# A change to a kernel

A Trainium2 kernel in raw Bass. Each change is traced through the code before it is run; then its result is given, and at the end why.

## The inputs

From the reference program:

~~~python
kernel_name = 'mk_conv_attn_hybrid_d4_conv_nchw512_r4_b388df'
~~~

The reference program's inputs, by name, type and shape:

~~~text
x: float32 [16, 128, 16, 16]
L0_conv_wq_r: float32 [128]
L0_conv_wv_r: float32 [64, 128]
L0_conv_w_up: float32 [128, 64]
L0_conv_wq_l: float32 [64, 128]
L0_conv_wv_l: float32 [64, 128]
L1_conv_W_fc: float32 [384, 128]
L1_conv_b_fc: float32 [384]
L1_conv_W_last: float32 [128, 128]
L1_conv_b_last: float32 [128]
L2_attn_Wq: float32 [128, 128]
L2_attn_Wk: float32 [128, 128]
L2_attn_Wv: float32 [128, 128]
L2_attn_Wo: float32 [128, 128]
L2_ffn_gate_weight: float32 [16, 128]
L2_ffn_w1: float32 [16, 512, 128]
L2_ffn_w2: float32 [16, 128, 512]
L3_attn_Wq: float32 [128, 128]
L3_attn_Wk: float32 [128, 128]
L3_attn_Wv: float32 [128, 128]
L3_attn_Wo: float32 [128, 128]
L3_attn_bo: float32 [128]
L3_ffn_Ws: float32 [128, 8]
L3_ffn_bs: float32 [8]
L3_ffn_W1: float32 [8, 128, 512]
L3_ffn_b1: float32 [8, 512]
L3_ffn_W2: float32 [8, 512, 128]
L3_ffn_b2: float32 [8, 128]
~~~

## The kernel

This version passes the check below. Parts that the changes do not touch are left out, as marked.

~~~python
import concourse.bass as bass
from concourse import mybir
from contextlib import ExitStack, contextmanager
FP32 = mybir.dt.float32
FP32R = mybir.dt.float32r
BF16 = mybir.dt.bfloat16
INT32 = mybir.dt.int32
UINT32 = mybir.dt.uint32
ALU = mybir.AluOpType
ACT = mybir.ActivationFunctionType
AX = mybir.AxisListType
C = 128
IMAGES, N = 16, 256
TOKENS = IMAGES * N
TILES = TOKENS // 128
H, D = 8, 16
# ... lines 17 to 19 left out
F = 512
# ... lines 21 to 24 left out
MASKED = -1e30
# ... lines 26 to 30 left out
def stage(nc, name):
    taken = []
    with ExitStack() as ctx:
        def sb(n, shape, dt=FP32):
            return ctx.enter_context(nc.sbuf_tensor(f"{name}_{n}", shape, dt))
        def sem(n):
            taken.append(ctx.enter_context(nc.semaphore(f"{name}_{n}")))
            return taken[-1]
        yield sb, sem
        with nc.Block() as block:
            @block.gpsimd
            def _(pool):
                for s in taken:
                    pool.sem_clear(s)
# ... lines 45 to 51 left out
def spatial_gate(nc, x, x_in, w, xf, tokens, consts, ps):
    with stage(nc, "gate") as (sb, sem):
# ... lines 54 to 56 left out
        mean, dev, square, spread, rstd, peak, total, pooled, gate, summed, vw, halves = (
            small[:, i, :] for i in range(12))
        group_mean = sb("group_mean", [128, IMAGES])
        prob = sb("prob", [128, 2, 2, N])
        weighted = sb("weighted", [128, 2, 2, N])
        wq_wide = sb("wq_wide", [128, 128])
        v_wide = sb("v_wide", [128, 4, 128])
        turned = sb("turned", [128, 3, 128])
# ... lines 65 to 83 left out
        prob_ready = sem("prob_ready")
# ... lines 85 to 97 left out
        tokens_ready = sem("tokens_ready")
        chained = sem("chained")
        with nc.Block() as block:
# ... lines 101 to 131 left out
                nc.tensor.transpose(ps[0:C2, 4, 0:IMAGES], q_small[:], consts["ident"][0:IMAGES, 0:IMAGES])\
# ... lines 133 to 194 left out
            def _(pool):
# ... lines 196 to 201 left out
                for m in range(IMAGES // 2):
# ... lines 203 to 206 left out
                    nc.gpsimd.tensor_tensor(out[:, m % 2, :], gated[:, m % 2].rearrange("p a n -> p (a n)"),
                                            x[:, 2 * m:2 * m + 2, :].rearrange("p b n -> p (b n)"),
                                            ALU.add).then_inc(out_ready, 1)
            @block.vector
            def _(dve):
# ... lines 212 to 216 left out
                nc.vector.tensor_copy(wq_wide[:], w["wq_r"][:, 0:1].to_broadcast([128, 128])).then_inc(weights_ready, 1)
# ... lines 218 to 221 left out
                last.then_inc(stats_ready, 1)
# ... lines 223 to 227 left out
                last.then_inc(mean_ready, 1)
# ... lines 229 to 238 left out
                nc.vector.tensor_tensor(spread, spread, square, ALU.add).then_inc(spread_ready, 1)
                dve.wait_ge(grouped, 2)
                nc.vector.tensor_scalar(dev, ps[:, 0, 0:IMAGES], 1.0 / N, GN_EPS, ALU.mult,
                                        ALU.add).then_inc(var_ready, 1)
                dve.wait_ge(std_ready, 1)
                link(nc.vector.reciprocal(rstd, square))
                for b in range(IMAGES):
                    nc.vector.tensor_scalar(xn[:, b, :], x[:, b, :], group_mean[:, b:b + 1], rstd[:, b:b + 1],
                                            ALU.subtract, ALU.mult).then_inc(xn_ready, 1)
                for m in range(IMAGES // 2 + 2):
                    if m < IMAGES // 2:
                        dve.wait_ge(logits_ready, m + 1)
                        nc.vector.tensor_reduce(out=peak[:, 2 * m:2 * m + 2],
                                                in_=ps[:, 1 + m % 2, :].rearrange("p (b n) -> p b n", b=2),
                                                axis=AX.X, op=ALU.max, negate=True).then_inc(peak_ready, 1)
                    if m >= 2:
                        dve.wait_ge(weighted_ready, m - 1)
                        nc.vector.tensor_reduce(out=pooled[:, 2 * m - 4:2 * m - 2], in_=weighted[:, (m - 2) % 2],
                                                axis=AX.X, op=ALU.add).then_inc(pooled_part, 1)
                dve.wait_ge(prob_ready, IMAGES // 2)
                dve.wait_ge(pooled_part, IMAGES // 2)
                link(nc.vector.reciprocal(peak, total))
                nc.vector.tensor_tensor(pooled, pooled, peak, ALU.mult).then_inc(pooled_ready, 1)
# ... lines 262 to 265 left out
                nc.vector.tensor_tensor(summed, summed, gate, ALU.mult).then_inc(small_on_dve, 1)
                dve.wait_ge(small_on_pe, 3)
                nc.vector.tensor_reduce(out=q_one[:, 0:1], in_=ps[0:IMAGES, 3, 0:C2], axis=AX.X, op=ALU.max,
                                        negate=True).then_inc(small_on_dve, 1)
                dve.wait_ge(small_on_act, 2)
                link(nc.vector.reciprocal(q_one[:, 2:3], q_one[:, 1:2]))
                nc.vector.tensor_scalar(q_small[:], q_exp[:], q_one[:, 2:3], None, ALU.mult).then_inc(small_on_dve, 1)
# ... lines 273 to 283 left out
                for m in range(IMAGES // 2):
# ... lines 285 to 287 left out
                    for a in range(2):
                        b = 2 * m + a
                        last = nc.vector.scalar_tensor_tensor(out=gated[:, m % 2, a, :], in0=xn[:, b, :],
                                                              scalar=gate[:, b:b + 1], in1=place[:, m % 2, a, :],
                                                              op0=ALU.mult, op1=ALU.mult)
                    last.then_inc(gated_ready, 1)
# ... lines 294 to 299 stand in the diff
              "linear": None}[mode]
    blocks = {"softmax": [(0, 0, 256, 0), (1, 0, 256, 256)], "window": [(0, 0, 192, 0), (1, 128, 128, 192)],
              "linear": [(0, 0, 256, 0), (1, 128, 128, 256)]}[mode]
    WIDE = sum(m for _, _, m, _ in blocks)
    ROOM = 384 if mode == "window" else WIDE
    LAG = 6
    with stage(nc, mode) as (sb, sem):
        xs = sb("xs", [128, 2, N])
        full = None if softmax else sb("full", [128, 2, N])
        high = sb("high", [128, 2, 2, N], FP32R)
        low = sb("low", [128, 2, 2, N], FP32R)
        stack = sb("stack", [128, 2, 8, N], FP32R)
        vaug = sb("vaug", [128, 2, 2, H, 32])
        prob = sb("prob", [128, H, ROOM])
        heads = sb("heads", [128, 2, 2, 128])
        recip = sb("recip", [128, 2, 2, 4])
        normed = sb("normed", [128, 2, 2, 4, 16])
        normedT = sb("normedT", [128, 2, 128])
        if softmax:
            negmax = sb("negmax", [128, 2, 2, 4])
            parts = sb("parts", [128, 2, 2, 2, 64], FP32R)
            maxT = sb("maxT", [128, 2, N], FP32R)
        xs_ready = [sem(f"xs_ready{u}") for u in range(2)]
        qk_projected = sem("qk_projected")
# ... lines 324 to 326 left out
        spread = sem("spread")
        query_stacks = sem("query_stacks")
        key_stacks = sem("key_stacks")
        v_projected = sem("v_projected")
        vaug_ready = sem("vaug_ready")
        zeros_set = sem("zeros_set")
        bias_added = sem("bias_added")
        scored = sem("scored")
        max_ready = sem("max_ready")
        high_max = sem("high_max")
        parts_ready = sem("parts_ready")
        max_turned = sem("max_turned")
        maxT_ready = sem("maxT_ready")
        key_scored = sem("key_scored")
        prob_ready = sem("prob_ready")
        causal_kept = sem("causal_kept")
        masked = sem("masked")
        weighted = sem("weighted")
        heads_ready = sem("heads_ready")
        heads_turned = sem("heads_turned")
        recip_ready = sem("recip_ready")
        normed_ready = sem("normed_ready")
        normed_turned = sem("normed_turned")
        normedT_ready = sem("normedT_ready")
        out_projected = sem("out_projected")
        tokens_ready = sem("tokens_ready")
        SCORE, KEY_SCORE, HEADS, MISC = 2, 4, 6, 7
        VALUES, OUTPUT = (MISC, MISC) if softmax else (2, 3)
# ... lines 355 to 385 left out
        def runs(n):
            return not isinstance(n, int) or 0 <= n < IMAGES
# ... lines 388 to 437 left out
                def project(n, u):
                    if after(n, 1):
                        pe.wait_ge(query_stacks, 2 * n)
                    for i in range(2):
                        mm = nc.tensor.matmul(ps[:, u, i * N:(i + 1) * N], w["qk"][:, i, :],
                                              src[:, bass.ds(n * N, N)],
                                              start=True, stop=True)
                    mm.then_inc(qk_projected, 1)
# ... lines 446 to 556 left out
                def turn_normed(n):
                    pe.wait_ge(normed_ready, 2 * n + 2)
                    for a in range(2):
                        mm = nc.tensor.transpose(ps[:, MISC, a * 128:(a + 1) * 128],
                                                 normed[:, a].rearrange("p g h d -> p (g h d)"), ident[:])
                    mm.then_inc(normed_turned, 1)
                def project_out(n):
                    pe.wait_ge(normedT_ready, n + 1)
                    if not softmax and after(n, 1):
                        pe.wait_ge(tokens_ready, n)
                    for a in range(2):
                        mm = nc.tensor.matmul(ps[:, OUTPUT, a * 128:(a + 1) * 128], normedT[:, a, :], w["o"][:],
                                              start=True, stop=True)
                    mm.then_inc(out_projected, 1)
# ... lines 571 to 630 left out
                def take_max(n, g):
                    act.wait_ge(max_turned, 2 * n + g + 1)
                    if after(n, 1):
                        act.wait_ge(key_scored, 8 * n + 4 * g - 4)
                    nc.scalar.activation(maxT[:, g, :], ps[:, SCORE + max_bank[g], 0:N],
                                         ACT.Copy).then_inc(maxT_ready, 1)
                def exponential(n, u, k):
                    act.wait_ge(key_scored, 8 * n + k + 1)
                    if after(n, 1):
                        act.wait_ge(weighted, 2 * n + k // 4 - 1)
                    nc.scalar.activation(prob[:, k, 0:WIDE], ps[:, KEY_SCORE + k % 2, 0:WIDE],
                                         ACT.Exp).then_inc(prob_ready, 1)
                def take_heads(n):
                    act.wait_ge(weighted, 2 * n + 2)
                    if after(n, 1):
                        act.wait_ge(heads_turned, n)
                    nc.scalar.activation(heads[:].rearrange("p g a n -> p (g a n)"), ps[:, HEADS, :],
                                         ACT.Copy).then_inc(heads_ready, 1)
                def take_normed(n):
                    act.wait_ge(normed_turned, n + 1)
                    if after(n, 1):
                        act.wait_ge(out_projected, n)
                    nc.scalar.activation(normedT[:].rearrange("p a n -> p (a n)"), ps[:, MISC, 0:N],
                                         ACT.Copy).then_inc(normedT_ready, 1)
# ... lines 655 to 775 left out
                def add_out(n):
                    dve.wait_ge(out_projected, n + 1)
                    if o_bias is not None and not after(n, 1):
                        dve.wait_ge(bias_added, TILES // 8)
                    at = tokens[:, bass.ds(2 * n, 2), :]
                    nc.vector.tensor_tensor(at, at, ps[:, OUTPUT, 0:N].rearrange("p (a c) -> p a c", a=2),
                                            ALU.add).then_inc(tokens_ready, 1)
# ... lines 783 to 810 left out
def layer_norm(nc, name, tokens, normed, xf, ident, ps, gate=None):
    CHUNK = 8 if gate is None else 4
# ... lines 813 to 817 left out
        turned_sb = sb("turned", [128, 2, CHUNK * 128]) if gate is not None else None
# ... lines 819 to 853 left out
                def normalise(c):
                    dve.wait_ge(scale_ready, c + 1)
                    for t in range(c * CHUNK, (c + 1) * CHUNK, 2):
                        last = nc.vector.tensor_scalar(normed[:, t, :], tokens[:, t, :], mean[:, t:t + 1],
                                                       rstd[:, t:t + 1], ALU.subtract, ALU.mult)
                    last.then_inc(dve_normed, 1)
# ... lines 860 to 939 left out
        first = sb("first", [128, TILES])
# ... lines 941 to 946 left out
        width = slots.shape[1]
# ... lines 948 to 962 left out
            def _(pe):
                pe.wait_ge(chosen_ready, 1)
                flat = select[:].rearrange("p t e -> p (t e)")
                nc.tensor.matmul(ps[:, 0, 0:TILES * experts], consts["before"][:], flat, start=True,
                                 stop=True).then_inc(counted, 1)
                nc.tensor.matmul(ps[:, 1, 0:TILES * experts], consts["ones"][:], flat, start=True,
                                 stop=True).then_inc(counted, 1)
                if beside:
                    beside_tensor(pe)
            @block.scalar
            def _(act):
                act.wait_ge(gap_ready, 1)
                if taken == 2:
                    nc.scalar.activation(first[:], first[:], ACT.Exp).then_inc(exp_ready, 1)
                else:
                    nc.scalar.activation(scratch[:].rearrange("p t e -> p (t e)"),
                                         scratch[:].rearrange("p t e -> p (t e)"), ACT.Exp).then_inc(exp_ready, 1)
                if beside:
                    beside_scalar(act)
            @block.sync
            def _(sp):
                sp.wait_ge(zero_set, 2 if width > C else 1)
                for i in range(tiles // 4):
                    sp.dma_start(slots[512 * i:512 * i + 512, :].rearrange("(a p) c -> p a c", p=128), zero[:])\
                        .then_inc(cleared, 16)
                sp.wait_ge(cleared, tiles // 4 * 16)
# ... lines 989 to 1104 left out
        at = s * 128 if isinstance(s, int) else sp.snap(s * 128)
# ... lines 1106 to 1135 left out
        mm = nc.tensor.matmul(ps[:, bank + r % 2, c * 128:(c + 1) * 128], own[:, r % ring, c * 128:(c + 1) * 128],
                              xT[:, r % 4, :], start=True, stop=True)
    mm.then_inc(up_done, 1)
def expert_sums(nc, slots, tile_expert, w1T, partial, consts, ps):
    with stage(nc, "sums") as (sb, sem):
# ... lines 1141 to 1145 left out
        turned, xT_ready, own_ready, up_done, hidden_ready, summed = (
            sem(n) for n in ("turned", "xT_ready", "own_ready", "up_done", "hidden_ready", "summed"))
        TURN, UP = 0, 2
# ... lines 1149 to 1152 left out
            def _(sp):
                load_slots(sp, slots, xs, loaded, turned, S2)
# ... lines 1155 to 1197 left out
def mix_means(nc, partial, tile_choice, w2, inverse, weight, tokens, consts, ps):
    PARTS = TILES * E2 // 128
    PER = 128 // E2
# ... lines 1201 to 1204 left out
        spread = sb("spread", [128, PER, C])
# ... lines 1206 to 1210 left out
        turned, weightT_ready, means_ready, means_turned, spread_ready, mixed, added, chained = (
            sem(n) for n in ("turned", "weightT_ready", "means_ready", "means_turned", "spread_ready", "mixed",
                             "added", "chained"))
# ... lines 1214 to 1222 left out
                    mm = nc.tensor.transpose(ps[0:S2, 1, c * 128:(c + 1) * 128], partial[:, :, c], consts["ident"][:])
# ... lines 1224 to 1247 left out
            def _(act):
                act.wait_ge(turned, 1)
                nc.scalar.activation(weightT[:].rearrange("p g t -> p (g t)"), ps[:, 0, :],
                                     ACT.Copy).then_inc(weightT_ready, 1)
                act.wait_ge(partial_turned, 1)
                nc.scalar.activation(partial_high[:], ps[0:S2, 1, :], ACT.Copy).then_inc(high_ready, 1)
# ... lines 1254 to 1282 left out
def expert_outputs(nc, slots, outputs, tile_expert, experts, b1_rows, consts, ps):
    with stage(nc, "expert") as (sb, sem):
# ... lines 1285 to 1289 left out
        before = sb("before", [128, 2, F])
# ... lines 1291 to 1296 left out
        turned, xT_ready, own_ready, up_done, before_ready, hidden_ready, down_done, y_ready = (
            sem(n) for n in ("turned", "xT_ready", "own_ready", "up_done", "before_ready", "hidden_ready",
                             "down_done", "y_ready"))
        TURN, UP, DOWN, BIAS = 0, 2, 4, 6
        def inside(s):
            return not isinstance(s, int) or s < S3
        with nc.Block() as block:
            @block.sync
            def _(sp):
                load_slots(sp, slots, xs, loaded, before_ready, S3)
# ... lines 1307 to 1330 left out
                nc.tensor.transpose(ps[:, BIAS, 0:E3 * FC], b1_rows[:], consts["ident"][0:E3 * FC, 0:E3 * FC])\
# ... lines 1332 to 1358 left out
            def _(dve):
# ... lines 1360 to 1372 left out
                def step(s, r):
# ... lines 1374 to 1383 left out
                    nc.vector.tensor_tensor(before[:, r % 2, :].rearrange("p (c n) -> p c n", c=FC),
                                            ps[:, UP + r % 2, :].rearrange("p (c n) -> p c n", c=FC),
                                            own[:, r, at_b1:at_b2, None]
                                            .to_broadcast([128, FC, 128]), ALU.add).then_inc(before_ready, 1)
# ... lines 1388 to 1392 left out
def add_outputs(nc, outputs, weight, tokens, gathered, out_dram, consts, ps):
    with stage(nc, "last") as (sb, sem):
        result = sb("result", [128, 8, 512])
        arrived = [sem(f"arrived{g}") for g in range(8)]
        scaled, added, turned, taken, stored = (sem(n) for n in ("scaled", "added", "turned", "taken", "stored"))
        with nc.Block() as block:
            @block.vector
            def _(dve):
                for g in range(8):
                    at = slice(4 * g, 4 * g + 4)
                    dve.wait_ge(arrived[g], 16)
                    nc.vector.tensor_tensor(gathered[:, at, :], gathered[:, at, :],
                                            weight[:, at, None].to_broadcast([128, 4, C]), ALU.mult).then_inc(scaled, 1)
                    dve.wait_ge(scaled, g + 1)
                    nc.vector.tensor_tensor(tokens[:, at, :], tokens[:, at, :], gathered[:, at, :],
                                            ALU.add).then_inc(added, 1)
            @block.tensor
            def _(pe):
                for g in range(8):
                    pe.wait_ge(added, g + 1)
                    if g >= 2:
                        pe.wait_ge(taken, g - 1)
                    for a in range(4):
                        mm = nc.tensor.transpose(ps[:, g % 2, a * 128:(a + 1) * 128], tokens[:, 4 * g + a, :],
                                                 consts["ident"][:])
                    mm.then_inc(turned, 1)
            @block.scalar
            def _(act):
                for g in range(8):
                    act.wait_ge(turned, g + 1)
                    nc.scalar.activation(result[:, g, :], ps[:, g % 2, :], ACT.Copy).then_inc(taken, 1)
# ... lines 1424 to 1436 left out
def build(nc, a, out):
    with ExitStack() as ctx:
        def sb(name, shape, dt=FP32, into=ctx):
            return into.enter_context(nc.sbuf_tensor(name, shape, dt))
        def sem(name):
            return ctx.enter_context(nc.semaphore(name))
        ps = ctx.enter_context(nc.psum_tensor("ps", [128, 8, 512], FP32))
        tokens = sb("tokens", [128, TILES, C])
        xf = sb("xf", [128, TOKENS])
        rows = sb("rows", [128, TILES, C + 1])
        normed = rows[:, :, 0:C]
        const_all = sb("const_all", [128, sum(width for width in CONSTS.values())])
        consts, at = {}, 0
        for k, width in CONSTS.items():
            consts[k] = const_all[:, at:at + width]
# ... lines 1452 to 1458 stand in the diff
        w = {k: sb(f"w_{k}", shape) for k, (_, shape) in first.items()}
        wqk = [sb(f"wqk{i}", [C, 2, 128]) for i in range(3)]
        wv = [sb(f"wv{i}", [C, 128]) for i in range(3)]
        wo = [sb(f"wo{i}", [128, C]) for i in range(3)]
        q_bias = sb("q_bias", [128, 2])
        v_bias = sb("v_bias", [128, 128])
        o_bias = sb("o_bias", [128, 2, C])
# ... lines 1466 to 1468 left out
        position = sb("position", [128, K2, TILES], UINT32)
# ... lines 1470 to 1475 left out
        slots = nc.dram_tensor("slots", (S2 * 128, C), FP32, kind="Internal").ap()
# ... lines 1477 to 1482 left out
        experts2 = ctx.enter_context(ExitStack())
        w1_raw = sb("w1_raw", [128, E2 * FC, C], into=experts2)
        w2 = sb("w2", [128, E2, F], into=experts2)
        first_input = ctx.enter_context(ExitStack())
# ... lines 1487 to 1497 stand in the diff
            fc_bias = sb("fc_bias", [1, 3 * 128], into=prep)
            fcT = sb("fcT", [C, 3 * 128], into=prep)
            wide_bias = sb("wide_bias", [1, 2 * 128], into=prep)
            turned, copied, biased = sem("turned"), sem("copied"), sem("biased")
            with nc.Block() as block:
                @block.sync
                def _(sp):
                    sp.dma_start(const_all[:], a["const_all"]).then_inc(consts_in, 16)
                    sp.dma_start(const_prep[:], a["const_prep"]).then_inc(raw_in, 16)
                    for k, (source, _) in first.items():
# ... lines 1508 to 1530 left out
                    sp.wait_ge(consts_in, 16 * (1 + len(first)))
                    sp.wait_ge(raw_in, 16 * 17)
                @block.tensor
                def _(pe):
                    pe.wait_ge(consts_in, 16 * (1 + len(first)))
                    pe.wait_ge(raw_in, 16 * 17)
                    for t in range(3):
                        nc.tensor.transpose(ps[:, 0, t * 128:(t + 1) * 128], raw_fc[:, t, :], consts["ident"][:])
                    for i in range(4):
                        nc.tensor.transpose(ps[:, 1, i * 128:(i + 1) * 128], raw[:, i, :], consts["ident"][:])
                    nc.tensor.transpose(ps[:, 2, 0:128], raw[:, 4, :], consts["ident"][:])
                    nc.tensor.transpose(ps[:, 3, 0:E2], raw_gate[:], consts["ident"][0:E2, 0:E2]).then_inc(turned, 1)
# ... lines 1543 to 1549 left out
                    mm.then_inc(turned, 1)
                @block.vector
                def _(dve):
                    dve.wait_ge(turned, 1)
# ... lines 1554 to 1560 stand in the diff
                    nc.vector.tensor_copy(wo[1][:], ps[:, 2, 0:128])
                    nc.vector.tensor_copy(gate2[:], ps[:, 3, 0:E2])
                    dve.wait_ge(copied, 1)
                    fc = fcT[:].rearrange("p (h t d) -> p t h d", h=H, t=3)
                    bias = fc_bias[:].rearrange("p (h t d) -> p t h d", h=H, t=3)
                    scale = float(D) ** -0.5
                    nc.vector.tensor_scalar(wqk[0][:, 0, :].rearrange("p (h d) -> p h d", h=H), fc[:, 0], scale,
                                            None, ALU.mult)
                    nc.vector.tensor_copy(wqk[0][:, 1, :].rearrange("p (h d) -> p h d", h=H), fc[:, 1])
                    nc.vector.tensor_copy(wv[0][:].rearrange("p (h d) -> p h d", h=H), fc[:, 2])
                    nc.vector.tensor_scalar(wqk[1][:, 0, :], ps[:, 1, 128:256], scale, None, ALU.mult)
                    nc.vector.tensor_copy(wqk[1][:, 1, :], ps[:, 1, 256:384])
                    nc.vector.tensor_scalar(wide_bias[:, 0:128].rearrange("p (h d) -> p h d", h=H), bias[:, 0], scale,
                                            None, ALU.mult)
                    nc.vector.tensor_copy(wide_bias[:, 128:256].rearrange("p (h d) -> p h d", h=H), bias[:, 1])\
# ... lines 1576 to 1591 stand in the diff
            route(nc, "route2", E2, K2, S2, None, consts, normed, slots, position, tile_expert, weight2, inverse,
                  tile_choice, ps, beside=turn_experts(nc, w1_raw, w1T, experts_in, ident, ps))
            expert_sums(nc, slots, tile_expert, w1T, partial, consts, ps)
            mix_means(nc, partial, tile_choice, w2, inverse, weight2, tokens, consts, ps)
# ... lines 1596 to 1598 left out
        with nc.Block() as block:
            @block.sync
            def _(sp):
                sp.dma_start(experts3[:, :, 0:F], a["L3_ffn_W1"].rearrange("e d f -> d e f")).then_inc(last_in, 16)
                for k in range(FC):
                    at = F + k * C
# ... lines 1605 to 1619 left out
            def _(sp):
                sp.wait_ge(last_in, 16 * (FC + 3))
        expert_outputs(nc, slots3, outputs, tile_expert, experts3, b1_rows, consts, ps)
        add_outputs(nc, outputs, weight3, tokens, normed, out, consts, ps)
def constants():
# ... lines 1625 to 1627 left out
    by_query = [row + 128 * i - column for i in range(2)]
    by_key = [column - (row + 128 * i) for i in range(2)]
    def blocks(first, second):
# ... lines 1631 to 1633 left out
    p3, column3 = np.arange(128)[:, None, None], np.arange(128)[None, None]
    pair = np.arange(4)[None, :, None]
    same = (p3 // 16 == 2 * pair + column3 // 64) & (p3 % 16 == column3 % 16)
    time = column3 % 64 // 16
    spread = np.stack([same & (time % 2 == 0), same & (time % 2 == 1),
                       same & (time // 2 == 0), same & (time // 2 == 1)], 1)
    arrays = {
        "ident": np.eye(128, dtype=np.float32),
        "group": (p // GROUP == p.T // GROUP).astype(np.float32) / GROUP,
        "before": (p < p.T).astype(np.float32),
        "ones": np.ones((128, 128), np.float32),
# ... lines 1645 to 1658 stand in the diff
    import concourse.bacc as bacc
    from concourse.bass_utils import run_bass_kernel_spmd
    nc = bacc.Bacc("TRN2", target_bir_lowering=False, num_devices=1)
    given = {k: np.ascontiguousarray(v) for k, v in inputs.items()}
    given.update({f"const_{k}": v for k, v in constants().items()})
    arrays, tensors = {}, {}
    for name, value in given.items():
        arrays[f"in_{name}"] = value
        tensors[name] = nc.dram_tensor(f"in_{name}", value.shape, mybir.dt.from_np(value.dtype),
# ... lines 1668 to 1672 left out
~~~

## The check

Each version is built for the chip and then run in the instruction-level simulator with its race detector on. The run must end, and the outputs must be finite and agree with the reference within bounds. A version can fail by a data race, a semaphore race, a deadlock, NaN or inf, wrong values, a read of memory that it has not written, or a refusal by the build. The simulator fills memory that was never written with NaN and refuses most reads of bytes that still belong to an earlier tile. The race detector takes semaphore waits and drains, with what follows from them, as order. Queue order serves between TensorE's matmuls and transposes, except in the row-tile case below; on another engine it does not order a compute instruction's write after an earlier compute instruction's read, whatever the distance. It also counts as data races, when nothing orders them, two engines on one PSUM bank and 32-partition quadrant, reads included; two matmuls from different row tiles of one tiling mode into one bank and quadrant; and two Pool instructions in which different Q7 cores both read or both write the same 16 partitions, the cores being counted from each operand's start partition. A wait on an engine's compute instruction covers its earlier compute instructions. Most reads of SBUF or PSUM bytes last written under another tensor's name are refused, padding included.

## Change 1, to the kernel above

~~~diff
--- before.py
+++ after.py
@@ -294,6 +294,375 @@
                     for b in (2 * m + 4, 2 * m + 5):
                         if b < IMAGES:
                             widen(b)
+def attend(nc, mode, src, tokens, w, consts, q_bias, key_scale, v_bias, o_bias, pick, window_mask, ps):
+    ident = consts["ident"]
+    windowed = mode == "window"
+    pieces = [(0, 0, 128, 0), (1, 64, 192, 128)] if windowed else [(0, 0, 256, 0), (1, 0, 256, 256)]
+    blocks = [(0, 0, 192, 0), (1, 128, 128, 192)] if windowed else [(0, 0, 256, 0), (1, 0, 256, 256)]
+    WIDE = sum(m for _, _, m, _ in blocks)
+    ROOM = 384 if windowed else WIDE
+    LAG = 5
+    SLOTS = 4 * IMAGES
+    SCORE, KEY_SCORE, PROJECT, HEADS, TURN, MISC = 0, 2, 4, 5, 6, 7
+    with stage(nc, mode) as (sb, sem):
+        query = sb("query", [128, 3, N])
+        key = sb("key", [128, 3, 2, N])
+        negmax = sb("negmax", [128, 2, 2, 4, 2])
+        parts = sb("parts", [128, 2, 128], FP32R)
+        maxT = sb("maxT", [128, 2, N], FP32R)
+        vaug = sb("vaug", [128, 2, 2, 2, 4, 32])
+        prob = sb("prob", [128, 4, 2, ROOM])
+        heads = sb("heads", [128, 2, 2, 128])
+        recip = sb("recip", [128, 16])
+        normed = sb("normed", [128, 2, 128])
+        normedT = sb("normedT", [128, 2, 128])
+        zeros_set = sem("zeros_set")
+        bias_added = sem("bias_added")
+        qk_projected = sem("qk_projected")
+        query_ready = sem("query_ready")
+        even_ready = sem("even_ready")
+        odd_ready = sem("odd_ready")
+        v_projected = sem("v_projected")
+        vaug_ready = sem("vaug_ready")
+        scored = sem("scored")
+        max_ready = sem("max_ready")
+        high_max = sem("high_max")
+        parts_ready = sem("parts_ready")
+        max_turned = sem("max_turned")
+        maxT_ready = sem("maxT_ready")
+        key_scored = sem("key_scored")
+        prob_ready = sem("prob_ready")
+        causal_kept = sem("causal_kept")
+        masked = sem("masked")
+        weighted = sem("weighted")
+        heads_ready = sem("heads_ready")
+        heads_turned = sem("heads_turned")
+        recip_ready = sem("recip_ready")
+        normed_ready = sem("normed_ready")
+        normed_turned = sem("normed_turned")
+        normedT_ready = sem("normedT_ready")
+        out_projected = sem("out_projected")
+        tokens_ready = sem("tokens_ready")
+        def runs(n):
+            return 0 <= n < IMAGES
+        def tiles(m):
+            return (2 * (m % 2), 2 * (m % 2) + 1), m // 2
+        with nc.Block() as block:
+            @block.gpsimd
+            def _(pool):
+                nc.gpsimd.memset(parts[:].bitcast(FP32), 0.0).then_inc(zeros_set, 1)
+                nc.gpsimd.memset(vaug[:], 0.0).then_inc(zeros_set, 1)
+                pool.wait_ge(zeros_set, 2)
+                nc.gpsimd.memset(vaug[:, :, :, :, :, 16:17], 1.0).then_inc(zeros_set, 1)
+                if windowed:
+                    nc.gpsimd.memset(prob[:, :, :, WIDE:], 0.0).then_inc(zeros_set, 1)
+                    pool.wait_ge(zeros_set, 4)
+                if o_bias is not None:
+                    for t in range(0, TILES, 8):
+                        nc.gpsimd.tensor_tensor(tokens[:, t:t + 8, :], tokens[:, t:t + 8, :],
+                                                o_bias[:, None, :].to_broadcast([128, 8, C]), ALU.add)\
+                            .then_inc(bias_added, 1)
+                if windowed:
+                    for t in range(SLOTS):
+                        pool.wait_ge(prob_ready, t + 1)
+                        both = prob[:, t % 4].rearrange("p h (b n) -> p h b n", b=2)
+                        causal, recent = both[:, :, :, 0:128], both[:, :, :, 64:192]
+                        nc.gpsimd.affine_select(out=causal, in_=causal, pattern=[[0, 2], [0, 2], [1, 128]], base=0,
+                                                channel_multiplier=-1, compare_op=ALU.is_ge, fill=0.0)\
+                            .then_inc(causal_kept, 1)
+                        pool.wait_ge(causal_kept, t + 1)
+                        nc.gpsimd.affine_select(out=recent, in_=recent, pattern=[[0, 2], [0, 2], [-1, 128]], base=-1,
+                                                channel_multiplier=1, compare_op=ALU.is_ge, fill=0.0)\
+                            .then_inc(masked, 1)
+            @block.tensor
+            def _(pe):
+                def project(n):
+                    if n >= 1:
+                        pe.wait_ge(query_ready, n)
+                        pe.wait_ge(even_ready, n)
+                        pe.wait_ge(odd_ready, n)
+                    if n >= 5:
+                        pe.wait_ge(tokens_ready, n - 4)
+                    for i in range(2):
+                        mm = nc.tensor.matmul(ps[:, PROJECT, i * N:(i + 1) * N], w["qk"][:, i, :],
+                                              src[:, n * N:(n + 1) * N], start=True, stop=True)
+                    mm.then_inc(qk_projected, 1)
+                def project_v(n):
+                    if n >= 1:
+                        pe.wait_ge(maxT_ready, n)
+                    for a in range(2):
+                        mm = nc.tensor.matmul(ps[:, MISC, a * 128:(a + 1) * 128],
+                                              src[:, n * N + a * 128:n * N + (a + 1) * 128], w["v"][:],
+                                              start=True, stop=True)
+                    mm.then_inc(v_projected, 1)
+                def score_pairs(s):
+                    t = s - LAG
+                    first, second = [], []
+                    if s < SLOTS:
+                        n, m = s // 4, s % 4
+                        if m == 0:
+                            pe.wait_ge(query_ready, n + 1)
+                            pe.wait_ge(even_ready, n + 1)
+                        if m == 2:
+                            pe.wait_ge(odd_ready, n + 1)
+                        if s >= 1:
+                            pe.wait_ge(max_ready, s)
+                    if t >= 0:
+                        if t % 4 == 0:
+                            pe.wait_ge(maxT_ready, t // 4 + 1)
+                        if t >= 1:
+                            pe.wait_ge(prob_ready, t)
+                    def by_query(i, piece):
+                        n, m = s // 4, s % 4
+                        groups, odd = tiles(m)
+                        rows = slice(32 * groups[i], 32 * groups[i] + 32)
+                        a, from_, width, at = piece
+                        return nc.tensor.matmul(ps[:, SCORE + i, at:at + width], query[rows, n % 3, a * 128:(a + 1) * 128],
+                                                key[rows, n % 3, odd, from_:from_ + width], start=True, stop=True)
+                    def less_maximum(i, block):
+                        n, m = t // 4, t % 4
+                        groups, odd = tiles(m)
+                        rows = slice(32 * groups[i], 32 * groups[i] + 32)
+                        b, from_, width, at = block
+                        nc.tensor.matmul(ps[:, KEY_SCORE + i, at:at + width], pick[rows, odd, :],
+                                         maxT[rows, n % 2, from_:from_ + width], start=True, stop=False)
+                    def by_key(i, block):
+                        n, m = t // 4, t % 4
+                        groups, odd = tiles(m)
+                        rows = slice(32 * groups[i], 32 * groups[i] + 32)
+                        b, from_, width, at = block
+                        return nc.tensor.matmul(ps[:, KEY_SCORE + i, at:at + width],
+                                                key[rows, n % 3, odd, b * 128:(b + 1) * 128],
+                                                query[rows, n % 3, from_:from_ + width], start=False, stop=True)
+                    for r in range(2):
+                        if t >= 0:
+                            for i in range(2):
+                                less_maximum(i, blocks[r])
+                        for i in range(2):
+                            if s < SLOTS:
+                                mm = by_query(i, pieces[r])
+                                if r == 1:
+                                    mm.then_inc(scored, 1)
+                            if t >= 0:
+                                mm = by_key(i, blocks[r])
+                                if r == 1:
+                                    mm.then_inc(key_scored, 1)
+                def turn_max(n):
+                    pe.wait_ge(parts_ready, n + 1)
+                    pe.wait_ge(vaug_ready, n + 1)
+                    for a in range(2):
+                        mm = nc.tensor.transpose(ps[:, MISC, a * 128:(a + 1) * 128], parts[:, a].bitcast(FP32), ident)
+                    mm.then_inc(max_turned, 1)
+                def weigh(n, g):
+                    if g == 0:
+                        pe.wait_ge(vaug_ready, n + 1)
+                        if n >= 1:
+                            pe.wait_ge(heads_ready, n)
+                    pe.wait_ge(masked if windowed else prob_ready, 4 * n + 2 * g + 2)
+                    products = [(0, 0, 192, 0), (1, 128, 128, 192)] if windowed else [(0, 0, 256, 0), (1, 0, 256, 256)]
+                    for b, from_, width, at in products:
+                        for r in range(4):
+                            c = g * N + from_
+                            mm = nc.tensor.matmul(ps[32 * r:32 * r + 32, HEADS, c:c + width], vaug[:, n % 2, b, g, r, :],
+                                                  prob[:, 2 * g + r // 2, r % 2, at:at + width], start=b == 0,
+                                                  stop=b == 1, skip_group_check=windowed)
+                    mm.then_inc(weighted, 1)
+                def turn_heads(n):
+                    pe.wait_ge(heads_ready, n + 1)
+                    if n >= 1:
+                        pe.wait_ge(normedT_ready, n)
+                    for g in range(2):
+                        for a in range(2):
+                            mm = nc.tensor.transpose(ps[:, TURN, (2 * g + a) * 128:(2 * g + a + 1) * 128],
+                                                     heads[:, g, a, :], ident)
+                    mm.then_inc(heads_turned, 1)
+                def turn_normed(n):
+                    pe.wait_ge(normed_ready, 2 * n + 2)
+                    for a in range(2):
+                        mm = nc.tensor.transpose(ps[:, TURN, a * 128:(a + 1) * 128], normed[:, a], ident)
+                    mm.then_inc(normed_turned, 1)
+                def project_out(n):
+                    pe.wait_ge(normedT_ready, n + 1)
+                    pe.wait_ge(odd_ready, min(n + 5, IMAGES))
+                    if n >= 1:
+                        pe.wait_ge(tokens_ready, n)
+                    for a in range(2):
+                        mm = nc.tensor.matmul(ps[:, PROJECT, a * 128:(a + 1) * 128], normedT[:, a, :],
+                                              w["o"][:], start=True, stop=True)
+                    mm.then_inc(out_projected, 1)
+                project(0)
+                for s in range(4 * (IMAGES + 3)):
+                    n, j = s // 4, s % 4
+                    if s < SLOTS + LAG:
+                        score_pairs(s)
+                    if j == 0:
+                        if runs(n - 1):
+                            turn_max(n - 1)
+                        if runs(n + 1):
+                            project(n + 1)
+                        if runs(n - 3):
+                            turn_normed(n - 3)
+                    if j == 1 and runs(n - 2):
+                        weigh(n - 2, 1)
+                    if j == 2:
+                        if runs(n):
+                            project_v(n)
+                        if runs(n - 3):
+                            project_out(n - 3)
+                        if runs(n - 2):
+                            turn_heads(n - 2)
+                    if j == 3 and runs(n - 1):
+                        weigh(n - 1, 0)
+            @block.scalar
+            def _(act):
+                def take_query(n):
+                    act.wait_ge(qk_projected, n + 1)
+                    if n >= 3:
+                        act.wait_ge(key_scored, 8 * n - 16)
+                    if q_bias is not None:
+                        took = nc.scalar.activation(query[:, n % 3, :], ps[:, PROJECT, 0:N], ACT.Identity,
+                                                    bias=q_bias[:, 0:1])
+                    else:
+                        took = nc.scalar.activation(query[:, n % 3, :], ps[:, PROJECT, 0:N], ACT.Copy)
+                    took.then_inc(query_ready, 1)
+                def take_even(n):
+                    nc.scalar.activation(key[:, n % 3, 0, :], ps[:, PROJECT, N:2 * N], ACT.Identity,
+                                         scale=key_scale[:, 0:1], bias=key_scale[:, 2:3]).then_inc(even_ready, 1)
+                def take_max(n):
+                    act.wait_ge(max_turned, n + 1)
+                    if n >= 2:
+                        act.wait_ge(key_scored, 8 * (n - 1))
+                    nc.scalar.activation(maxT[:, n % 2, :], ps[:, MISC, 0:N], ACT.Copy).then_inc(maxT_ready, 1)
+                def exponential(t):
+                    act.wait_ge(key_scored, 2 * t + 2)
+                    if t >= 4:
+                        act.wait_ge(weighted, 2 * (t // 4 - 1) + t % 4 // 2 + 1)
+                    nc.scalar.activation(prob[:, t % 4, :, 0:WIDE], ps[:, KEY_SCORE:KEY_SCORE + 2, 0:WIDE],
+                                         ACT.Exp).then_inc(prob_ready, 1)
+                def take_heads(n):
+                    act.wait_ge(weighted, 2 * n + 2)
+                    if n >= 1:
+                        act.wait_ge(heads_turned, n)
+                    nc.scalar.activation(heads[:].rearrange("p g a n -> p (g a n)"), ps[:, HEADS, :],
+                                         ACT.Copy).then_inc(heads_ready, 1)
+                def take_normed(n):
+                    act.wait_ge(normed_turned, n + 1)
+                    if n >= 1:
+                        act.wait_ge(out_projected, n)
+                    nc.scalar.activation(normedT[:].rearrange("p a n -> p (a n)"), ps[:, TURN, 0:N],
+                                         ACT.Copy).then_inc(normedT_ready, 1)
+                take_query(0)
+                take_even(0)
+                for s in range(4 * (IMAGES + 3)):
+                    n, j = s // 4, s % 4
+                    if 0 <= s - LAG < SLOTS:
+                        exponential(s - LAG)
+                    if j == 0:
+                        if runs(n - 1):
+                            take_max(n - 1)
+                        if runs(n + 1):
+                            take_query(n + 1)
+                    if j == 1:
+                        if runs(n + 1):
+                            take_even(n + 1)
+                        if runs(n - 3):
+                            take_normed(n - 3)
+                    if j == 2 and runs(n - 2):
+                        take_heads(n - 2)
+            @block.vector
+            def _(dve):
+                def take_odd(n):
+                    dve.wait_ge(even_ready, n + 1)
+                    nc.vector.tensor_scalar(key[:, n % 3, 1, :], ps[:, PROJECT, N:2 * N], key_scale[:, 1:2],
+                                            key_scale[:, 3:4], ALU.mult, ALU.add).then_inc(odd_ready, 1)
+                def take_values(n):
+                    dve.wait_ge(v_projected, n + 1)
+                    if n == 0:
+                        dve.wait_ge(zeros_set, 3)
+                    if n >= 2:
+                        dve.wait_ge(weighted, 2 * n - 2)
+                    for a in range(2):
+                        out = vaug[:, n % 2, a, :, :, 0:16]
+                        got = ps[:, MISC, a * 128:(a + 1) * 128].rearrange("p (r g d) -> p g r d", g=2, d=D)
+                        if v_bias is None:
+                            last = nc.vector.tensor_copy(out, got)
+                        else:
+                            last = nc.vector.tensor_tensor(
+                                out, got, v_bias[:].rearrange("p (r g d) -> p g r d", g=2, d=D), ALU.add)
+                    last.then_inc(vaug_ready, 1)
+                def maximum(s):
+                    (r, _), odd = tiles(s % 4)
+                    dve.wait_ge(scored, 2 * s + 2)
+                    if not windowed:
+                        last = nc.vector.tensor_reduce(out=negmax[:, s // 4 % 2, :, r:r + 2, odd].rearrange("p a r -> p r a"),
+                                                       in_=ps[:, SCORE:SCORE + 2, :].rearrange(
+                                                           "p r (a n) -> p r a n", a=2),
+                                                       axis=AX.X, op=ALU.max, negate=True)
+                    else:
+                        for i in range(2):
+                            for a, _, width, at in pieces:
+                                got = ps[:, SCORE + i, at:at + width]
+                                last = nc.vector.tensor_tensor_reduce(
+                                    out=got, in0=got, in1=window_mask[:, at:at + width], scale=1.0, scalar=MASKED,
+                                    op0=ALU.add, op1=ALU.max, accum_out=negmax[:, s // 4 % 2, a, r + i, odd:odd + 1])
+                    last.then_inc(max_ready, 1)
+                def split_max(n):
+                    dve.wait_ge(max_ready, 4 * n + 4)
+                    if n == 0:
+                        dve.wait_ge(zeros_set, 1)
+                    else:
+                        dve.wait_ge(max_turned, n)
+                    split = parts[:].rearrange("p a (r h i) -> p a r h i", r=4, i=2)
+                    high, low = split[:, :, :, 0:2, 0], split[:, :, :, 0:2, 1]
+                    if not windowed:
+                        nc.vector.tensor_copy(high, negmax[:, n % 2]).then_inc(high_max, 1)
+                        dve.wait_ge(high_max, n + 1)
+                        nc.vector.tensor_tensor(low, negmax[:, n % 2], high.bitcast(FP32), ALU.subtract)\
+                            .then_inc(parts_ready, 1)
+                    else:
+                        nc.vector.tensor_scalar(high, negmax[:, n % 2], -1.0, None, ALU.mult).then_inc(high_max, 1)
+                        dve.wait_ge(high_max, n + 1)
+                        for a in range(2):
+                            last = nc.vector.scalar_tensor_tensor(
+                                out=low[:, a], in0=negmax[:, n % 2, a], scalar=-1.0, in1=high[:, a].bitcast(FP32),
+                                op0=ALU.mult, op1=ALU.subtract)
+                        last.then_inc(parts_ready, 1)
+                def normalise(n):
+                    dve.wait_ge(heads_turned, n + 1)
+                    turned = ps[:, TURN, :].rearrange("p (g a r d) -> p g a r d", g=2, a=2, r=4)
+                    nc.vector.reciprocal(recip[:], turned[:, :, :, :, 16].rearrange("p g a r -> p (g a r)"))\
+                        .then_inc(recip_ready, 1)
+                    dve.wait_ge(recip_ready, n + 1)
+                    if n >= 1:
+                        dve.wait_ge(normed_turned, n)
+                    for a in range(2):
+                        nc.vector.tensor_tensor(
+                            normed[:, a].rearrange("p (r g d) -> p g r d", g=2, d=D), turned[:, :, a, :, 0:16],
+                            recip[:].rearrange("p (g a r) -> p g a r", g=2, a=2)[:, :, a, :, None]
+                            .to_broadcast([128, 2, 4, 16]), ALU.mult).then_inc(normed_ready, 1)
+                def add_out(n):
+                    dve.wait_ge(out_projected, n + 1)
+                    if o_bias is not None and n == 0:
+                        dve.wait_ge(bias_added, TILES // 8)
+                    at = tokens[:, 2 * n:2 * n + 2, :]
+                    nc.vector.tensor_tensor(at, at, ps[:, PROJECT, 0:N].rearrange("p (a c) -> p a c", a=2),
+                                            ALU.add).then_inc(tokens_ready, 1)
+                take_odd(0)
+                for s in range(4 * (IMAGES + 3)):
+                    n, j = s // 4, s % 4
+                    if s < SLOTS:
+                        maximum(s)
+                        if j == 3:
+                            split_max(n)
+                    if j == 1 and runs(n + 1):
+                        take_odd(n + 1)
+                    if j == 2 and runs(n):
+                        take_values(n)
+                    if j == 3:
+                        if runs(n - 2):
+                            normalise(n - 2)
+                        if runs(n - 3):
+                            add_out(n - 3)
 def attention(nc, mode, src, tokens, w, ident, q_bias, v_bias, o_bias, spread_rows, pick, mask, ps):
     softmax = mode != "linear"
     pieces = {"softmax": [(0, 0, 256, 0), (1, 0, 256, 256)], "window": [(0, 0, 128, 0), (1, 64, 192, 128)],
@@ -1452,7 +1821,8 @@
             at += width
         window = sb("window", [128, 320], BF16)
         spread_rows = sb("spread_rows", [128, 4, 4, 128], FP32R)
-        pick = sb("pick", [128, 4, 128], FP32R)
+        pick = sb("pick", [128, 2, 128], FP32R)
+        key_scale = sb("key_scale", [128, 2, 4])
         first = {"wq_r": (a["L0_conv_wq_r"].rearrange("(c o) -> c o", o=1), [C, 1]),
                  "wv_r": (a["L0_conv_wv_r"], [C2, C]), "w_up": (a["L0_conv_w_up"], [C, C2]),
                  "wq_l": (a["L0_conv_wq_l"], [C2, C]), "wv_l": (a["L0_conv_wv_l"], [C2, C])}
@@ -1487,11 +1857,12 @@
         x = sb("x", [128, IMAGES, N], into=first_input)
         x_in = [sem(f"x_in{i}") for i in range(4)]
         with ExitStack() as prep:
-            prep_widths = (320, 4 * 4 * 128, 4)
+            prep_widths = (320, 4 * 4 * 128, 2, 4)
             const_prep = sb("const_prep", [128, sum(prep_widths)], into=prep)
             window32 = const_prep[:, 0:prep_widths[0]]
             spread32 = const_prep[:, prep_widths[0]:sum(prep_widths[0:2])]
-            pick32 = const_prep[:, sum(prep_widths[0:2]):]
+            pick32 = const_prep[:, sum(prep_widths[0:2]):sum(prep_widths[0:3])]
+            parity32 = const_prep[:, sum(prep_widths[0:3]):]
             raw_fc = sb("raw_fc", [128, 3, C], into=prep)
             raw = sb("raw", [128, 5, C], into=prep)
             raw_gate = sb("raw_gate", [E2, C], into=prep)
@@ -1554,7 +1925,8 @@
                     nc.vector.tensor_copy(window[:], window32)
                     nc.vector.tensor_copy(spread_rows[:].rearrange("p i g n -> p (i g n)"), spread32)
                     nc.vector.tensor_copy(rows[:, :, C:C + 1].bitcast(UINT32), consts["token"][:, :, None])
-                    nc.vector.tensor_copy(pick[:], pick32[:, :, None].to_broadcast([128, 4, 128]))
+                    nc.vector.tensor_copy(pick[:], pick32[:, :, None].to_broadcast([128, 2, 128]))
+                    nc.vector.tensor_copy(key_scale[:], parity32[:, None, :].to_broadcast([128, 2, 4]))
                     nc.vector.tensor_copy(fcT[:], ps[:, 0, 0:384]).then_inc(copied, 1)
                     nc.vector.tensor_copy(wo[0][:], ps[:, 1, 0:128])
                     nc.vector.tensor_copy(wv[1][:], ps[:, 1, 384:512])
@@ -1576,16 +1948,18 @@
                         .then_inc(biased, 1)
                     dve.wait_ge(turned, 2)
                     nc.vector.tensor_copy(q_bias[:], ps[:, 4, 0:2])
+                    nc.vector.tensor_tensor(key_scale[:, 0, 2:4], parity32[:, 0:2],
+                                            ps[:, 4, 1:2].to_broadcast([128, 2]), ALU.mult)
                     nc.vector.tensor_copy(v_bias[:], ps[:, 5, 0:128])
         ident = consts["ident"]
         masks = {"rows": window, "keep": consts["causal"]}
         weights = [{"qk": wqk[i], "v": wv[i], "o": wo[i]} for i in range(3)]
         spatial_gate(nc, x, x_in, w, xf, tokens, consts, ps)
         first_input.close()
-        attention(nc, "softmax", xf, tokens, weights[0], ident, q_bias, v_bias, o_bias[:, 0, :], spread_rows, pick,
-                  masks, ps)
+        attend(nc, "softmax", xf, tokens, weights[0], consts, q_bias, key_scale[:, 0], v_bias, o_bias[:, 0, :], pick,
+               None, ps)
         layer_norm(nc, "norm0", tokens, normed, xf, ident, ps)
-        attention(nc, "window", xf, tokens, weights[1], ident, None, None, None, spread_rows, pick, masks, ps)
+        attend(nc, "window", xf, tokens, weights[1], consts, None, key_scale[:, 1], None, None, pick, window, ps)
         layer_norm(nc, "norm1", tokens, normed, None, ident, ps, gate2)
         with ExitStack() as turning:
             w1T = sb("w1T", [128, E2, F], into=turning)
@@ -1645,14 +2019,15 @@
         "window": blocks(seen(by_query[0])[:, 0:128], seen(by_query[1])[:, 64:]).astype(np.float32),
         "causal": blocks(by_key[0] >= 0, by_key[1][:, 128:] >= 0).astype(np.float32),
         "spread": spread.reshape(128, 16 * 128).astype(np.float32),
-        "pick": ((p % 64 < 8) & (p % 4 == np.arange(4)[None])).astype(np.float32),
+        "pick": ((p % 32 < 4) & (p % 32 // 2 == np.arange(2)[None])).astype(np.float32),
+        "parity": ((p // 16 % 2 == np.arange(4)[None]) & (np.arange(4)[None] < 2)).astype(np.float32),
         "index": np.tile(np.arange(E2, dtype=np.float32) - E2, (128, 1)),
         "row": p.astype(np.float32),
         "token": (p + 128 * np.arange(TILES)[None]).astype(np.float32),
         "tile": np.tile(np.arange(S2, dtype=np.float32), (128, 1)),
         "part": (p // E2 == np.arange(128 // E2)[None]).astype(np.float32),
     }
-    prep = [arrays.pop(k) for k in ("window", "spread", "pick")]
+    prep = [arrays.pop(k) for k in ("window", "spread", "pick", "parity")]
     return {"all": np.concatenate([arrays[k] for k in CONSTS], 1), "prep": np.concatenate(prep, 1)}
 def kernel(**inputs):
     import numpy as np
~~~

### Trace

**Step 1. The hunks.**
- Hunk 1 adds `attend`: new SBUF buffers `query`, `key`, `negmax`, `parts`, `maxT`, `vaug`, `prob`, `heads`, `recip`, `normed`, `normedT`. PSUM banks are SCORE 0-1, KEY_SCORE 2-3, PROJECT 4, HEADS 5, TURN 6, MISC 7. It has 27 semaphores.
- Hunk 2: `pick` becomes [128, 2, 128]; `key_scale` [128, 2, 4] is new.
- Hunk 3: `prep_widths` gains a width of 4; `parity32` is new.
- Hunk 4: VectorE copies fill `pick` and all of `key_scale`.
- Hunk 5: a `tensor_tensor` rewrites `key_scale[:, 0, 2:4]` from bank 4; two `attention` calls become `attend`.
- Hunk 6: constants `pick` and `parity`.

**Step 2. Prep widths.** 320 + 2048 + 2 + 4 matches window, spread (16·128), pick (2 columns) and parity (4 columns). `parity` columns 2-3 are zero. These counts agree.

**Step 3. Two writes to `key_scale` on VectorE.** Is the second write ordered after the full copy? The copy precedes `tensor_copy(fcT...).then_inc(copied, 1)`, and `dve.wait_ge(copied, 1)` follows. A wait on an engine's compute instruction covers its earlier compute instructions, so that wait closes it. The bank 4 read follows `dve.wait_ge(turned, 2)` and has a single PSUM input, which is legal.

**Step 4. Row tiles in `score_pairs`.** `tiles(m)` gives groups (0, 1) for m = 0, 2 and groups (2, 3) for m = 1, 3. Index i selects the bank.
- Bank SCORE+0 takes rows 0-31 at s = 0 and rows 64-95 at s = 1. Are those two row tiles ordered? `pe.wait_ge(max_ready, s)` follows `maximum(s-1)`, which waited for `scored >= 2s`. They are ordered.
- KEY_SCORE banks: `pe.wait_ge(prob_ready, t)` follows `exponential(t-1)`, which waited for `key_scored >= 2t`.
- Within one slot, `less_maximum(i)` and `by_key(i)` share both rows and bank. With r = 1, `start=True` clears the bank bits only after group r = 0 has stopped.

**Step 5. Bank 4, image projections.**
- `take_query(n)` waits on `qk_projected >= n+1`. `take_even` follows on ScalarE with no wait of its own, behind that same wait.
- `take_odd(n)` on VectorE waits on `even_ready >= n+1`, which covers both ScalarE reads.
- `project(n)` waits for all three readers of n-1. `project(n+1)` at j = 0 of step n follows `project_out(n-4)`, issued at step n-1, and needs `add_out(n-4)` done, that is `tokens_ready >= n-3`. The code waits `(n+1)-4 = n-3` from argument 5 on. The first conflict is `project_out(0)` at s = 14 against `project(5)` at s = 16, which waits for 1.
- `project_out(0)` waits on `odd_ready >= 5`, which is `take_odd(4)`, the reader of `project(4)` from s = 12. For the last trip, `min(20, 16) = 16`.

**Step 6. Bank 7.** The order is `project_v(n)`, `take_values(n)` on VectorE, `turn_max(n)`, `take_max(n)` on ScalarE, then `project_v(n+1)`. The links are `v_projected`, `vaug_ready >= n+1`, `max_turned` and `maxT_ready >= n+1`. Every link has its wait.

**Step 7. Banks 5 and 6.**
- `weigh(n, 0)` waits on `heads_ready >= n`, and `take_heads(n)` waits on `weighted >= 2n+2`.
- `weigh(n, 0)` writes columns 0-255 and `weigh(n, 1)` writes columns 256-511. Each r has its own quadrant.
- Softmax mode: b = 0 starts and b = 1 adds, which is a complete group.
- Window mode: b = 0 writes columns 0-191 with start; b = 1 adds onto 128-191 and overwrites 192-255, whose bits the start cleared. The Trainium skill, "PSUM — Partial Sum Buffer", states that a matmul without the first flag overwrites where the bit is clear.
- Bank 6: `turn_heads(n)` waits on `normedT_ready >= n`, `normalise` on `heads_turned`, `turn_normed` on `normed_ready >= 2n+2`, and `take_normed` on `normed_turned`.

**Step 8. SBUF reuse.**
- `query` and `key` slot n % 3: `take_query(3)` waits on `key_scored >= 8`, the end of image 0. `take_odd` inherits that through `even_ready`.
- `prob` slot t % 4: `exponential(4)` waits on `weighted >= 1`, and `exponential(6)` on `weighted >= 2`. The Pool masks precede `weigh` through `masked`.
- `negmax` slot 0: does `maximum(8)` overwrite what `split_max(0)` read? `split_max(1)` waits on `max_ready >= 8` and on `high_max >= 2`, both later VectorE instructions, so the read is covered.
- `recip`: `normalise(n)` follows `heads_turned >= n+1`, behind `normedT_ready >= n`, behind `normed_ready >= 2n`.
- In window mode the memset of `prob[..., 320:]` is waited on by Pool alone, and only Pool reads those columns.

**Step 9. Deadlock.**
- `score_pairs(5)` has t = 0 and needs `maxT_ready >= 1`. `turn_max(0)` is issued at s = 4, and `take_max(0)` at ScalarE s = 4, before `exponential(0)`.
- `weigh(0, 0)` at s = 7 needs `prob_ready >= 2`, from ScalarE s = 6. `weigh(0, 1)` at s = 9 needs 4, from s = 8.
- `exponential(4)` at s = 9 finds `weighted = 1`.
- `take_query(3)` at s = 8 needs `key_scored >= 8`, produced by `score_pairs(8)`, whose own waits need ScalarE and VectorE only through s = 7.
- `project(4)` at s = 12 needs `take_odd(3)` from VectorE s = 9. `take_values(2)` at s = 10 needs `weighted >= 2`.
- The tail ends with `project_out(15)` at s = 74 and `add_out(15)` at s = 75. No cycle appears.

**Step 10. Values.** `parts` column 32r + 2h + i holds head parity h, with high or low part i. `pick` selects p % 32 in {0, 1} for odd = 0 and {2, 3} for odd = 1, which matches. `key[..., odd]` keeps the 16 rows of head 2·group + odd. In `weigh`, quadrant r reads slot 2g + r//2 and i = r % 2, so group r and parity g give head 2r + g, matching `(r g d)`. The mask `recent` keeps c <= p + 63 in block-local columns; the reference window is left out.

**Step 11. Operand legality.**
- `parts[:]` views an allocated tensor, with `.bitcast(FP32)` for the memset and the transposes.
- `turned[:, :, :, :, 16].rearrange("p g a r -> p (g a r)")` has steps 256, 128 and 32, which merge to one step of 32.
- The score banks mix FP32R matmuls (`pick`, `maxT`, 32 rows) with FP32 ones in a single accumulation group. The Trainium skill does not say whether a 32-row FP32R operand is accepted.
- `tensor_tensor_reduce` in window mode reads PSUM through `in0` only and writes 4-byte values in place. `affine_select` touches SBUF only, from partition 0.
- The memset writes `parts` as FP32 bytes, and the transposes read them as FP32.

**Step 12. Semaphore counts.** `zeros_set` reaches 1, 2, 3, 4 from one Pool stream. Can `dve.wait_ge(zeros_set, 1)` be met by the `vaug` memset and not the `parts` memset? The two have no wait between them. By `split_max(0)` at s = 3, however, `take_values(0)` at s = 2 has already waited for 3. Pool itself waits for 2, which needs both increments.

**Step 13. Weighing.** The waits on all eight banks and on the reused buffers close in the printed lines, and the head mapping is consistent. The riskiest new access is bank 4, shared by projections and outputs; `pe.wait_ge(tokens_ready, n - 4)` and `pe.wait_ge(odd_ready, min(n + 5, IMAGES))` close it. The remaining exposure is a build refusal of an instruction form, such as the 32-row FP32R matmul or `tensor_tensor_reduce`, and after that a race among the Pool instructions. No printed line establishes either, so the version is expected to pass.

Verdict before the run: it passes the check (chance of passing: 57 in 100).

### Result

The version passed the check. It also gave the right result on a Trainium2 chip.

## Why change 1 passed

A near version failed with a data race:

~~~text
PsumBankConflict: PSUM bank conflict (core 0): Activation READ(ps) and the earlier DVE READ(ps) both use PSUM bank 4, partitions 0-31, and nothing orders them: the earlier instruction is DVE instruction #129 and engine Activation is only synchronized with DVE instructions through #128.
[cut]
~~~

From that version to this one (the hunks that bear on the fault; 9 others are left out):

~~~diff
--- before.py
+++ after.py
@@ -570,7 +573,5 @@
             def _(dve):
                 def take_odd(n):
-                    dve.wait_ge(qk_projected, n + 1)
-                    if n >= 3:
-                        dve.wait_ge(key_scored, 8 * n - 16)
+                    dve.wait_ge(even_ready, n + 1)
                     nc.vector.tensor_scalar(key[:, n % 3, 1, :], ps[:, PROJECT, N:2 * N], key_scale[:, 1:2],
                                             key_scale[:, 3:4], ALU.mult, ALU.add).then_inc(odd_ready, 1)
~~~

The tightest place is PSUM bank 4 (`PROJECT`), which two engines read after every `project(n)`. ScalarE reads columns `0:N` in `take_query` and `N:2 * N` in `take_even`, and VectorE reads `N:2 * N` in `take_odd`.

The check counts two engines on one bank and 32-partition quadrant as a race, reads included. The Trainium skill, "PSUM — Partial Sum Buffer", agrees: a ScalarE read beside a VectorE read raises the collision error on trn2, for the same or for disjoint columns.

`dve.wait_ge(even_ready, n + 1)` in `take_odd` keeps the readers apart. `take_even` is the later of the two ScalarE reads, so a wait on it covers `take_query` too. The next ScalarE read follows `project(n + 1)`, which waits for `odd_ready >= n + 1`.

In the near version `take_odd` waited on `qk_projected >= n + 1`, the same wait as `take_query`, so both engines were released onto the bank together. Its message reports an Activation read and an earlier DVE read of bank 4, partitions 0-31, with the Activation engine synchronized only through DVE #128. In the printed `attend`, VectorE reads that bank only in `take_odd` and, much later, in `add_out`, so #129 is likely `take_odd(0)`. The near version on the chip: not run.

The trace in hindsight. Step 5 decided it, by noting that `take_odd(n)` waits on `even_ready >= n+1`, which covers both ScalarE reads.

The count in step 1 holds: the `sem(...)` lines from `zeros_set` to `tokens_ready` number 27.

Step 10 could not compare the window mask with the reference, which is left out, and step 11 left the 32-row FP32R matmul open, and step 13 also `tensor_tensor_reduce`. The build accepted both forms, the race detector reported nothing among the Pool instructions, and the outputs agreed in the simulator and, separately, on the chip.

Step 13 ranked the projection-against-output sharing of bank 4 as riskiest; the near version failed on the two readers of that bank.

To carry over. When the evacuation of one PSUM bank and quadrant is split between ScalarE and VectorE, check that one reader is ordered after the other, as by a wait on the other's semaphore; both waiting only on the matmul's semaphore leaves two reads of one bank and quadrant unordered.
